# A change to a kernel

A Trainium2 kernel in raw Bass. Each change is traced through the code before it is run; then its result is given, and at the end why.

## The inputs

From the reference program:

~~~python
kernel_name = 'mk_hybrid_d1_jaxref_r4_432eb4'
~~~

The reference program's inputs, by name, type and shape:

~~~text
L0_attn_a_x: float32 [16, 512, 256]
L0_attn_a_ln1_w: float32 [256]
L0_attn_a_ln1_b: float32 [256]
L0_attn_a_ln2_w: float32 [256]
L0_attn_a_ln2_b: float32 [256]
L0_attn_a_time_decay: float32 [256]
L0_attn_a_time_first: float32 [256]
L0_attn_a_time_mix_k: float32 [1, 1, 256]
L0_attn_a_time_mix_v: float32 [1, 1, 256]
L0_attn_a_time_mix_r: float32 [1, 1, 256]
L0_attn_a_w_key: float32 [256, 256]
L0_attn_a_w_value: float32 [256, 256]
L0_attn_a_w_recept: float32 [256, 256]
L0_attn_a_w_output: float32 [256, 256]
L0_attn_a_f_time_mix_k: float32 [1, 1, 256]
L0_attn_a_f_time_mix_r: float32 [1, 1, 256]
L0_attn_a_f_w_key: float32 [256, 1024]
L0_attn_a_f_w_recept: float32 [256, 256]
L0_attn_a_f_w_value: float32 [1024, 256]
L0_attn_b_conv_w: float32 [256, 1, 4]
L0_attn_b_conv_b: float32 [256]
L0_attn_b_W_r: float32 [256, 256]
L0_attn_b_b_r: float32 [256]
L0_attn_b_W_i: float32 [256, 256]
L0_attn_b_b_i: float32 [256]
L0_attn_b_log_a: float32 [256]
L0_attn_b_W_out: float32 [256, 256]
L0_attn_b_gamma: float32 [256]
L0_ffn_scores: float32 [1024, 8]
L0_ffn_expert_weights: float32 [1024, 2]
L0_ffn_expert_indices: int32 [1024, 2]
L0_ffn_w1: float32 [8, 256, 1024]
L0_ffn_w2: float32 [8, 1024, 256]
L0_ffn_bias: float32 [256]
~~~

## The kernel

This version passes the check below. Parts that the changes do not touch are left out, as marked.

~~~python
import concourse.bass as bass
from concourse import mybir
from collections import namedtuple
from contextlib import ExitStack
F32 = mybir.dt.float32
F32R = mybir.dt.float32r
I32 = mybir.dt.int32
ALU = mybir.AluOpType
ACT = mybir.ActivationFunctionType
B, T, D = 16, 512, 256
P = 128
DC = D // P
TC = T // P
# ... lines 14 to 64 left out
RecBufs = namedtuple("RecBufs", "xc cv cv_parts rg ig aa om hs fo")
class Steps:
    def __init__(self, sem, names, runs, unit=1):
        self.sem, self.names, self.runs, self.unit = sem, names, runs, unit
    def count(self, run, name):
        return (run * len(self.names) + self.names.index(name) + 1) * self.unit
# ... lines 71 to 75 left out
    before = sum(n - n % NT <= m < n for m in MIXED)
    return PLAIN + before if n in MIXED else n % NT - before
def landed(n, part):
    return 16 * (n + 3 * sum(m < n for m in MIXED) + (2 * part if n in MIXED else 1))
def numbered(name, n):
    return [f"{name}{k}" for k in range(n)]
# ... lines 82 to 89 left out
def set_of(p):
    return int(p in SECOND_SET)
def hat_of(p):
    return 2 if p in HAT_IN_HIDDEN else int(p == HAT_IN_MIDDLE)
def hybrid_kernel(nc, x, vecs, bias_row, gamma_row, w_key, w_value, w_recept, w_output, f_w_key, f_w_recept,
                  f_w_value, w_r_t, w_i_t, w_out_t, expert_weights, expert_indices, w1, w2, out):
    ctx = ExitStack()
    with ctx:
# ... lines 98 to 101 left out
        def steps(name, names, runs):
            return Steps(sem(name), names, runs)
# ... lines 104 to 116 left out
        kw = [sb(f"kw_{part}", [P, 3, DC, D], F32R) for part in ("hi", "lo")]
        wo = sb("wo", [P, DC, D])
        fwk = [sb(f"fwk_{part}", [P, DC, FF], F32R) for part in ("hi", "lo")]
        fwr = sb("fwr", [P, DC, D])
        fwv = sb("fwv", [P, FC, D])
        gw = [sb(f"gw_{part}", [P, 2, DC, D], F32R) for part in ("hi", "lo")]
        gwo = sb("gwo", [P, DC, D])
# ... lines 124 to 173 left out
        rec_sets = [recurrence_set(space, cv_parts1), recurrence_set(timely, cv_parts2)]
# ... lines 175 to 200 left out
        def note(rows, n):
            note_at[0] += n
            return ew[0:rows, note_at[0] - n:note_at[0]]
# ... lines 204 to 214 left out
        psum = ctx.enter_context(nc.psum_tensor("psum", [P, 8, T], F32))
        bank_t = psum[:, 0:DC, :]
        rows_t = psum[:, 0:2, :].rearrange("p a (b n) -> p (a b) n", n=D)
# ... lines 218 to 241 left out
        ln1 = steps("ln1", numbered("st", TC) + numbered("ag", TC) + ["neg", "v0", "v1"], B)
        ln2 = steps("ln2", numbered("st", TC) + numbered("ag", TC) + ["neg", "v0"], B)
        ln3 = steps("ln3", numbered("st", TC) + numbered("ag", TC) + ["neg", "v0"], B)
        hat1 = steps("hat1", ["pow"] + numbered("h", TC) + ["keep"], B)
        hat2 = steps("hat2", ["pow"] + numbered("h", TC), B)
        hat3 = steps("hat3", ["pow"] + numbered("h", TC), B)
        tr_in = steps("tr_in", ["t"], B)
        tr_mid = steps("tr_mid", ["t"], B)
        tr_rec = steps("tr_rec", ["t"], B)
        ev1 = steps("ev1", numbered("e", DC), B)
        ev2 = steps("ev2", numbered("e", DC), B)
        ev3 = steps("ev3", numbered("x", DC) + numbered("c", DC), B)
        keep_y = steps("keep_y", numbered("y", TC), B)
        bias_spread = sem("bias_spread")
        plus_bias = landings("plus_bias", ["b"], B - NB)
        plus_z = landings("plus_z", ["z"], B)
        plus_bias2 = [landings(f"plus_bias2{n}", ["b"], (B - NB) // 2) for n in range(2)]
        mix1 = steps("mix1", ["d"] + numbered("k", DC) + numbered("v", DC) + numbered("r", DC), B)
        key_hi, value_hi, recept_hi = (steps(f"{name}_hi", ["hi"], B - 1) for name in ("key", "value", "recept"))
        key_lo, value_lo, recept_lo = (steps(f"{name}_lo", ["lo"], B - 1) for name in ("key", "value", "recept"))
        kvr = steps("kvr", numbered("k", DC) + numbered("v", DC) + numbered("r", DC), B)
        kvr_out = steps("kvr_out", numbered("k", DC) + numbered("v", DC) + numbered("r", DC), B)
        tops = steps("tops", ["i"] + numbered("m", DC), B)
        weight_now = steps("weight_now", numbered("q", DC), B)
        surplus = steps("surplus", numbered("d", DC), B)
        decays_in = steps("decays_in", ["below", "in"], B)
        ahead_made = sem("ahead_made")
        betas = steps("betas", numbered("b", DC), B)
        decayed = steps("decayed", ["dv"], B)
        weighted = steps("weighted", ["gv"], B)
        alphas = steps("alphas", numbered("a", DC), B)
        numerator = steps("numerator", ["num"], B)
        denominator = steps("denominator", ["den"], B)
        mixture = steps("mixture", ["gate", "out"], B)
        weight_made = steps("weight_made", ["g"], B)
        decays_out = steps("decays_out", ["dec"], B)
        inverse_made = steps("inverse_made", ["ln", "inv"], B)
        proj = steps("proj", ["o"], B)
        zsum = steps("zsum", ["z"], B)
        mix2 = steps("mix2", ["d"] + numbered("k", DC) + numbered("r", DC), B)
        mix2_hi = steps("mix2_hi", ["hi"], B)
        mix2_lo = steps("mix2_lo", ["lo"], B)
        fk = steps("fk", numbered("f", FC), B)
        relu = steps("relu", numbered("f", FC), B)
        sq = steps("sq", numbered("f", FC), B)
        fr = steps("fr", ["f"], B)
        fr_out = steps("fr_out", ["s"], B)
        fv = steps("fv", numbered("f", FC), B)
        comb = steps("comb", ["a", "g"], B)
        summed = landings("summed", ["x"], B - 1)
        summed_last = steps("summed_last", ["x"], 1)
        conv = steps("conv", [f"c{j}{c}" for j in (2, 1, 0) for c in range(DC)], B)
        conv_hi = steps("conv_hi", ["hi"], B)
        conv_lo = steps("conv_lo", ["lo"], B)
        gates = steps("gates", numbered("r", DC) + numbered("i", DC), B)
        gates_out = steps("gates_out", numbered("r", DC) + numbered("i", DC), B)
        decays_made = steps("decays_made", numbered("a", DC), B)
        root = steps("root", ["ln", "sc"], B)
        gin = steps("gin", ["in"], B)
        gin_b = steps("gin_b", ["b"], B)
        rec_na = steps("rec_na", ["na"], B - len(SQUARES))
# ... lines 303 to 309 stand in the diff
        res = landings("res", ["o"], B - 2)
        res_last = steps("res_last", ["o14", "o15"], 1)
        last_pow = steps("last_pow", ["ln", "p"], 1)
        route = steps("route", ["idx", "expert", "one", "rank", "n", "u", "p", "uf", "two", "left", "upto", "shift", "from", "at",
                                "ends", "moved", "row", "pos", "past", "past2", "second", "late", "tab", "slot"], 1)
        route_pe = steps("route_pe", ["spread", "counts", "ends", "slots", "experts"], 1)
        masks_made = sem("masks_made")
        idx_loaded = sem("idx_loaded")
        table_zeroed = sem("table_zeroed")
        table_written = sem("table_written")
        table_loaded = sem("table_loaded")
        lnf = steps("lnf", numbered("st", NCH) + numbered("ag", NCH) + ["neg", "v0"], 2)
        experts_rstd = sem("experts_rstd")
        experts_hat = steps("experts_hat", numbered("h", NCH), 2)
        xf_stored = sem("xf_stored")
        slot_loaded = [sem(f"slot_loaded{n}") for n in range(2)]
        gathered = [sem(f"gathered{n}") for n in range(2)]
        xs_t = sem("xs_t")
        xst_ready = sem("xst_ready")
        up = steps("up", ["a", "b"], 2 * NT)
        gelu = steps("gelu", ["a", "b"], 2 * NT)
        rows_up = steps("rows_up", ["a", "b"], len(MIXED))
        turned = steps("turned", ["a", "b"], len(MIXED))
        half_down = steps("half_down", ["h"], len(MIXED))
        tiles_done = sem("tiles_done")
        y_out = sem("y_out")
        y_stored = sem("y_stored")
        picks = [sem(f"picks{c}") for c in range(NCH)]
        biased = landings("biased", numbered("b", NB), 2)
        merged = steps("merged", [f"{n}{c}" for c in range(NCH) for n in ("p", "q")], 2)
        block = ctx.enter_context(nc.Block())
        def wide(ap, n):
            return ap[:].unsqueeze(1).to_broadcast([P, n, D])
        def col(name, c):
            return vec[:, COL[name] + c:COL[name] + c + 1]
        def rows_of(b):
            return xf[:, TC * b:TC * (b + 1), :] if b < NB else rows_ring[:, (b - NB) % NX]
        def load_turn(b):
            return max(b - 2, REC_TURN[ORDER.index(b - NX)] + 1 if NB + NX <= b < B else 0)
        def without_experts(p):
            return sum(b >= NB for b in ORDER[:p + 1]) - 1
        def await_bias2(eng, p):
            n = without_experts(p)
            if ORDER[p] >= NB:
                eng.wait_ge(plus_bias2[n % 2].sem, plus_bias2[n % 2].count(n // 2, "b"))
        def await_summed(eng, b):
            if b < B - 1:
                eng.wait_ge(summed.sem, summed.count(b, "x"))
            else:
                eng.wait_ge(summed_last.sem, summed_last.count(0, "x"))
        def await_apart(eng, semaphore, value):
            eng.wait_ge(semaphore, value)
            eng.sem_inc(passed, 1)
        @block.sync
        def _(sp):
# ... lines 365 to 381 left out
            for dst, src in ((wo, w_output), (fwr, f_w_recept), (fwv, f_w_value), (gwo, w_out_t)):
# ... lines 383 to 617 left out
        def _(pool):
# ... lines 619 to 740 left out
            def scaled_input(p):
                s = rec_sets[set_of(p)]
# ... lines 743 to 748 left out
            def residual(p):
# ... lines 750 to 752 left out
                pool.dma_start(rows_of(ORDER[p]).rearrange("p c d -> p (c d)"),
                               rec_sets[set_of(p)].fo.rearrange("p c d -> p (c d)"), accum_op=ALU.add).then_inc(res.sem, 16)
# ... lines 755 to 1033 left out
        def _(act):
# ... lines 1035 to 1103 left out
                act.wait_ge(fr.sem, fr.count(b, "f"))
                await_step(act, summed, b - 1, "x")
                nc.scalar.activation(sf[:].rearrange("p c d -> p (c d)"), bank_t.rearrange("p a t -> p (a t)"),
                                     ACT.Tanh, scale=0.5).then_inc(fr_out.sem, 1)
            def conv_in(p):
                s = rec_sets[set_of(p)]
                act.wait_ge(tr_rec.sem, tr_rec.count(p, "t"))
                await_step(act, gin, previous(p, set_of), "in")
                await_step(act, gates, previous(p, set_of), "i1")
                act.wait_ge(cols_made, 4 + set_of(p))
                for c in range(DC):
                    nc.scalar.activation(s.xc[:, c, 3:T + 3], bank_t[:, c, :], ACT.Copy).then_inc(ev3.sem, 1)
                for c in range(DC):
                    nc.scalar.activation(s.cv[:, c, :], bank_t[:, c, :], ACT.Identity, bias=col("conv_b", c),
                                         scale=col("conv3", c)).then_inc(ev3.sem, 1)
            def high_of_mix(b):
                await_step(act, fk, b - 1, f"f{FC - 1}")
                act.wait_ge(mix2.sem, mix2.count(b, "k1"))
                nc.scalar.activation(xfk[0][:], xfk_whole, ACT.Copy).then_inc(mix2_hi.sem, 1)
            def high_of_conv(p):
                s = rec_sets[set_of(p)]
                await_step(act, rec, previous(p, set_of), "h1")
                await_step(act, gin_b, previous(p, set_of), "b")
                act.wait_ge(conv.sem, conv.count(p, "c01"))
                nc.scalar.activation(s.cv_parts[0], s.cv[:], ACT.Copy).then_inc(conv_hi.sem, 1)
            def decay_gates_out(p):
                s = rec_sets[set_of(p)]
                await_step(act, res, previous(p, set_of), "o")
                for c in range(DC):
                    act.wait_ge(gates.sem, gates.count(p, f"r{c}"))
                    nc.scalar.activation(s.rg[:, c, :], ring[f"gr{c}"], ACT.Tanh, bias=half_b[:, c:c + 1], scale=0.5)\
                        .then_inc(gates_out.sem, 1)
            def input_gates_out(p):
                s = rec_sets[set_of(p)]
                for c in range(DC):
                    act.wait_ge(gates.sem, gates.count(p, f"i{c}"))
                    nc.scalar.activation(s.ig[:, c, :], ring[f"gi{c}"], ACT.Tanh, bias=half_b[:, DC + c:DC + c + 1],
                                         scale=0.5).then_inc(gates_out.sem, 1)
            def decays(p):
                if p == 0:
                    act.wait_ge(log_steps, LOG_STEPS)
                s = rec_sets[set_of(p)]
                act.wait_ge(gates.sem, gates.count(p, "i1"))
                for c in range(DC):
                    act.wait_ge(gates_out.sem, gates_out.count(p, f"r{c}"))
                    nc.scalar.activation(s.aa[:, c, :], s.rg[:, c, :], ACT.Exp, bias=log_a4[:, c:c + 1],
                                         scale=log_a4[:, c:c + 1]).then_inc(decays_made.sem, 1)
                if p in SQUARES:
                    for c in range(DC):
                        nc.scalar.activation(s.om[:, c, :], s.rg[:, c, :], ACT.Exp, bias=log_a8[:, c:c + 1],
                                             scale=log_a8[:, c:c + 1]).then_inc(squares.sem, 1)
            def root_of(p):
                s = rec_sets[set_of(p)]
                act.wait_ge(rec_om.sem, rec_om.count(p, "om"))
                nc.scalar.activation(s.om[:], s.om[:], ACT.Ln, scale=-0.25).then_inc(root.sem, 1)
# ... lines 1159 to 1167 stand in the diff
                        .then_inc(sumsq.sem, 1)
            def tile_columns(n):
                act.wait_ge(xs_t, n + 1)
                if n:
                    await_step(act, up, n - 1, "b")
                nc.scalar.activation(xst[:].rearrange("p a n -> p (a n)"), bank_e[:, 0:D], ACT.Copy).then_inc(xst_ready, 1)
            def rows_of_two(n, half_no):
                await_step(act, up, n, "ab"[half_no])
                nc.scalar.activation(hid_rows[half_no][:], bank_e, ACT.Copy).then_inc(rows_up.sem, 1)
            def gelu_of(n, half_no):
                if n == NT:
                    await_step(act, tr_rec, HAT_IN_HIDDEN[-1], "t")
                if n in MIXED:
                    await_step(act, turned, MIXED.index(n), "ab"[half_no])
                else:
                    await_step(act, up, n, "ab"[half_no])
                nc.scalar.activation(hidt[:, 4 * half_no:4 * half_no + 4, :].rearrange("p j n -> p (j n)"), bank_e,
                                     ACT.Gelu).then_inc(gelu.sem, 1)
            def rows_back(n):
                t = tile_of(n)
                act.wait_ge(tiles_done, n + 1)
                if n:
                    act.wait_ge(y_stored, 16 * n)
                nc.scalar.activation(ys[:], bank_e[:, 0:D], ACT.Copy).then_inc(y_out, 1)
                act.wait_ge(y_out, n + 1)
                act.dma_start(ys_rows[t * P:(t + 1) * P, :], ys[:]).then_inc(y_stored, 16)
            def turn_first():
                split_kvr_high()
                norm_in(0)
            def turn_0():
                keys_out(0)
                values_out(0)
                decay_exps(0)
                nc.scalar.preload_act_table_set(GELU_TANH)
                receptances_out(0)
                nc.scalar.preload_act_table_set(LOG_EXP)
                weight_exp(0)
                act.wait_ge(fk_loaded, 16)
                nc.scalar.activation(fwk[0][:], fwk_whole, ACT.Copy).then_inc(split_his, 1)
                inverse(0)
                act.wait_ge(gates_loaded, 32)
                nc.scalar.activation(gw[0][:], gw_whole, ACT.Copy).then_inc(split_his, 1)
                act.wait_ge(weights_loaded, 96)
                nc.scalar.mul(wo[:], wo[:], 0.5).then_inc(split_his, 1)
                norm_in(1)
                high_of_value(1)
                high_of_key(1)
                nc.scalar.mul(fwv[:], fwv[:], 0.5).then_inc(split_his, 1)
                high_of_receptance(1)
                norm_mid(0)
                keys_out(1)
                values_out(1)
            def turn_1():
                nc.scalar.preload_act_table_set(GELU_TANH)
                receptances_out(1)
# ... lines 1223 to 2065 left out
        def _(pe):
# ... lines 2067 to 2082 left out
            def rows(dst, src, w, chunks, st, tokens=range(TC)):
                for k in tokens:
                    for c in range(chunks):
                        last = nc.tensor.matmul(dst[:, k, :], src[:, c, k * P:(k + 1) * P], w[:, c, :],
                                                start=c == 0, stop=c == chunks - 1)
                last.then_inc(st.sem, 1)
# ... lines 2089 to 2123 left out
                await_step(pe, relu, b - 2, "f7")
                for c in range(DC):
                    if c:
                        pe.wait_ge(kvr_out.sem, kvr_out.count(b, "k0"))
                    columns_of(ring[f"v{c}"], b, 1, c, xv, value_parts)
            def recept_columns(b):
                if b:
                    pe.wait_ge(recept_lo.sem, recept_lo.count(b - 1, "lo"))
                else:
                    pe.wait_ge(mix1.sem, mix1.count(b, "r1"))
                for c in range(DC):
                    await_step(pe, kvr_out, b, ("k1", "v0")[c])
                    columns_of(ring[f"r{c}"], b, 2, c, xr, recept_parts)
            def outputs(b):
                if b == 0:
                    pe.wait_ge(split_his, 3)
                    pe.wait_ge(weights_loaded, 6 * 16)
                pe.wait_ge(mixture.sem, mixture.count(b, "out"))
                rows(rows_t, mixed, wo, DC, proj)
            def channel_key(b, j, gates_between=-1):
                if j == 0:
                    if b == 0:
                        pe.wait_ge(split_los, 1)
                    pe.wait_ge(mix2_lo.sem, mix2_lo.count(b, "lo"))
                if j < 3:
                    await_step(pe, kvr_out, b + 1, ("v1", "r0", "r1")[j])
                    await_step(pe, relu, b - 1, ("f5", "f6", "f7")[j])
                elif j < 5:
                    pe.wait_ge(relu.sem, relu.count(b, f"f{j - 3}"))
                else:
                    await_step(pe, gates_out, gates_between, ("r1", "i0", "i1")[j - 5])
                    await_step(pe, relu, b, ("f3", "f4", "f2")[j - 5])
                columns_split(ring[f"f{j}"], fwk, j, xfk, fk)
            def channel_value(b, j):
                pe.wait_ge(sq.sem, sq.count(b, f"f{j}"))
                if b == 0:
                    pe.wait_ge(split_his, 4)
                if j == 0:
                    await_step(pe, comb, b - 1, "g")
                for k in range(TC):
                    last = nc.tensor.matmul(rows4[:, k, :], hid[:, j % NHID, k * P:(k + 1) * P], fwv[:, j, :],
                                            start=j == 0 and k % 2 == 0, stop=j == FC - 1, skip_group_check=True)
                last.then_inc(fv.sem, 1)
            def receptances(b):
                pe.wait_ge(mix2.sem, mix2.count(b, "r1"))
                rows(rows_t, xfr, fwr, DC, fr)
            def gate_products(p, first_freed):
                if p == 0:
                    pe.wait_ge(split_los, 2)
                pe.wait_ge(conv_lo.sem, conv_lo.count(p, "lo"))
                for n, name in enumerate("ri"):
                    for c in range(DC):
                        if (n, c) != (1, 1):
                            await_step(pe, *first_freed[2 * n + c])
                        else:
                            pe.wait_ge(gates_out.sem, gates_out.count(p, "r0"))
# ... lines 2180 to 2186 stand in the diff
                    pe.wait_ge(y_out, n)
                for c in range(DC):
                    last = nc.tensor.transpose(bank_e[:, c * P:(c + 1) * P], xs[n % 2][:, c * P:(c + 1) * P], ident[:])
                last.then_inc(xs_t, 1)
            def tile_up(n, half_no):
                if half_no == 0:
                    pe.wait_ge(xst_ready, n + 1)
                    pe.wait_ge(slot_loaded[0], landed(n, 1))
                else:
                    await_step(pe, gelu, n, "a")
                for j in range(4):
                    for c in range(DC):
                        at = (4 * half_no + j) * P
                        last = nc.tensor.matmul(bank_e[:, j * P:(j + 1) * P], ew1[:, c, at:at + P], xst[:, c, :],
                                                start=c == 0, stop=c == DC - 1)
                last.then_inc(up.sem, 1)
            def tile_down(n):
                await_step(pe, gelu, n, "b")
                pe.wait_ge(slot_loaded[1], landed(n, 1))
                for j in range(FC):
                    last = nc.tensor.matmul(bank_e[:, 0:D], hidt[:, j, :], ew2[:, j, :], start=j == 0, stop=j == FC - 1)
                last.then_inc(tiles_done, 1)
            def unit_rows(x):
                return slice(x * UNIT, (x + 1) * UNIT)
            def two_up(n, half_no):
                if half_no == 0:
                    pe.wait_ge(xst_ready, n + 1)
                else:
                    await_step(pe, rows_up, MIXED.index(n), "a")
                pe.wait_ge(slot_loaded[half_no], landed(n, 1))
                for c in range(DC):
                    for x in range(2):
                        last = nc.tensor.matmul(bank_e[unit_rows(x), :], xst[:, c, unit_rows(x)], two_w1[half_no][:, x, c, :],
                                                start=c == 0, stop=c == DC - 1)
                last.then_inc(up.sem, 1)
            def two_turn(n, half_no):
                await_step(pe, rows_up, MIXED.index(n), "b")
                if half_no:
                    await_step(pe, gelu, n, "a")
                for j in range(4):
                    last = nc.tensor.transpose(bank_e[:, j * P:(j + 1) * P], hid_rows[half_no][:, j * P:(j + 1) * P], ident[:])
                last.then_inc(turned.sem, 1)
            def two_down(n):
                await_step(pe, gelu, n, "b")
                for half_no in range(2):
                    pe.wait_ge(slot_loaded[half_no], landed(n, 2))
                    for j in range(4 * half_no, 4 * half_no + 4):
                        for x in range(2):
                            last = nc.tensor.matmul(bank_e[unit_rows(x), 0:D], hidt[:, j, unit_rows(x)],
                                                    two_w2[half_no][:, x, j % 4, :], start=j == 0, stop=j == FC - 1)
                    if half_no == 0:
                        last.then_inc(half_down.sem, 1)
                last.then_inc(tiles_done, 1)
            def routing_spread():
                pe.wait_ge(masks_made, 18)
# ... lines 2242 to 3009 left out
        def _(dve):
# ... lines 3011 to 3181 left out
            def residual_mid(b):
                dve.wait_ge(proj.sem, proj.count(b, "o"))
                dve.wait_ge(keep_y.sem, keep_y.count(b, f"y{TC - 1}"))
                nc.vector.tensor_tensor(z[:], rows_t, y[:], ALU.add).then_inc(zsum.sem, 1)
# ... lines 3186 to 3189 left out
            def gated_values(b):
                dve.wait_ge(fr_out.sem, fr_out.count(b, "s"))
                dve.wait_ge(fv.sem, fv.count(b, f"f{FC - 1}"))
                for part in (slice(0, TC // 2), slice(TC // 2, TC)):
                    nc.vector.scalar_tensor_tensor(sf[:, part, :], sf[:, part, :], 1.0, rows4[:, part, :],
# ... lines 3195 to 3204 left out
                                            rstd[n][:, col0 + c:col0 + c + 1], ALU.add, ALU.mult).then_inc(st.sem, 1)
            def rows_in():
                rows_scaled(xhat[0], rows_of(0), 0, TC, hat1, 0)
            def rows_mid(b):
                await_step(dve, tr_mid, b - 1, "t")
                await_step(dve, fr, b - 1, "f")
                rows_scaled(xhat[1], z, 1, 0, hat2, b)
            def third_stats(p):
                b = ORDER[p]
                if b < NB:
                    dve.wait_ge(merged.sem, merged.count(0, f"q{TC * (b + 1) - 1}"))
                else:
                    await_summed(dve, b)
                await_step(dve, hat3, p - 1, f"h{TC - 1}")
                norm_stats(rows_of(b), 2, ln3, p, TC)
            def taps(p):
                s = rec_sets[set_of(p)]
                dve.wait_ge(ev3.sem, ev3.count(p, "c1"))
                for j in (2, 1, 0):
                    for c in range(DC):
                        if j < 2:
                            dve.wait_ge(conv.sem, conv.count(p, f"c{j + 1}{c}"))
                        nc.vector.scalar_tensor_tensor(s.cv[:, c, :], s.xc[:, c, j:j + T], col(f"conv{j}", c), s.cv[:, c, :],
                                                       ALU.mult, ALU.add).then_inc(conv.sem, 1)
            def split_taps(p):
                s = rec_sets[set_of(p)]
                await_step(dve, rec, previous(p, set_of), "h1")
                await_step(dve, gin_b, previous(p, set_of), "b")
                if p not in HI_OF_RECS:
                    dve.wait_ge(conv.sem, conv.count(p, "c01"))
                    high_part(s.cv, s.cv_parts, conv_hi)
                low_part(s.cv, s.cv_parts, p, conv_hi, conv_lo)
            def scales(p):
                s = rec_sets[set_of(p)]
                if p in SQUARES:
                    dve.wait_ge(squares.sem, squares.count(SQUARES.index(p), "q1"))
                else:
                    run = len([q for q in range(p) if q not in SQUARES])
                    dve.wait_ge(decays_made.sem, decays_made.count(p, "a1"))
                    nc.vector.tensor_tensor(s.om[:], s.aa[:], s.aa[:], ALU.mult).then_inc(rec_na.sem, 1)
                    dve.wait_ge(rec_na.sem, rec_na.count(run, "na"))
                nc.vector.tensor_scalar(s.om[:], s.om[:], -1.0, -TINY, ALU.add, ALU.min).then_inc(rec_om.sem, 1)
            def recur(p):
                s = rec_sets[set_of(p)]
                dve.wait_ge(decays_made.sem, decays_made.count(p, "a1"))
                dve.wait_ge(gin_b.sem, gin_b.count(p, "b"))
                for c in range(DC):
                    nc.vector.tensor_tensor_scan(s.hs[:, c, :], s.aa[:, c, :], s.ig[:, c, :], 0.0, ALU.mult, ALU.add)\
                        .then_inc(rec.sem, 1)
            def mean_square(p):
                dve.wait_ge(sumsq.sem, sumsq.count(p, f"s{TC - 1}"))
                nc.vector.tensor_scalar(msq[:], ssq[:], 1.0 / D, EPS_RMS, ALU.mult, ALU.add).then_inc(fin.sem, 1)
            def finish(p):
                s = rec_sets[set_of(p)]
                if p < B - 1:
# ... lines 3260 to 3266 stand in the diff
            def route_first():
                dve.wait_ge(idx_loaded, 16)
                nc.vector.tensor_copy(choice_f, choice_i.rearrange("c (p k) -> c k p", k=TOPK)).then_inc(route.sem, 1)
            def route_ranks():
                dve.wait_ge(route_pe.sem, route_pe.count(0, "spread"))
                nc.vector.tensor_copy(expert_at, bank_e[:, P:P + 1]).then_inc(route.sem, 1)
                dve.wait_ge(route.sem, route.count(0, "expert"))
                nc.vector.tensor_scalar(onehot, bank_e[:, 0:P], expert_at, None, ALU.is_equal).then_inc(route.sem, 1)
                dve.wait_ge(route.sem, route.count(0, "one"))
                nc.vector.tensor_tensor_scan(rank, ones.to_broadcast([P, P]), onehot, 0.0, ALU.mult, ALU.add)\
                    .then_inc(route.sem, 1)
            def route_counts():
                dve.wait_ge(route_pe.sem, route_pe.count(0, "counts"))
                nc.vector.tensor_scalar(nunits_i[:, 0:1], bank_e[:, P + 1:P + 2], float(UNIT - 1), None, ALU.add)\
                    .then_inc(route.sem, 1)
                dve.wait_ge(route.sem, route.count(0, "n"))
                for n, size in enumerate((UNIT, P)):
                    nc.vector.tensor_scalar(nunits_i[:, n + 1:n + 2], nunits_i[:, 0:1], size.bit_length() - 1, None,
                                            ALU.logical_shift_right).then_inc(route.sem, 1)
                dve.wait_ge(route.sem, route.count(0, "p"))
                nc.vector.tensor_copy(nunits, nunits_i[:, 1:3]).then_inc(route.sem, 1)
                dve.wait_ge(route.sem, route.count(0, "uf"))
                units, pairs = nunits[:, 0:1], nunits[:, 1:2]
                nc.vector.tensor_scalar(of_pairs[:, 0:1], pairs, 2.0, None, ALU.mult).then_inc(route.sem, 1)
                nc.vector.scalar_tensor_tensor(of_pairs[:, 1:2], pairs, -2.0, units, ALU.mult, ALU.add).then_inc(route.sem, 1)
                nc.vector.tensor_scalar(singles_shift, pairs, -2.0 * UNIT, float(UNIT * (UNITS - 1)), ALU.mult, ALU.add)\
                    .then_inc(route.sem, 1)
            def route_second():
                dve.wait_ge(route_pe.sem, route_pe.count(0, "ends"))
                nc.vector.tensor_scalar(shift, bank_e[:, P + 2:P + 3], -1.0, None, ALU.add).then_inc(route.sem, 1)
                nc.vector.scalar_tensor_tensor(single_from, nunits[:, 1:2], 2.0 * UNIT, bank_e[:, P + 3:P + 4],
                                               ALU.mult, ALU.subtract).then_inc(route.sem, 1)
                dve.wait_ge(route.sem, route.count(0, "upto"))
                nc.vector.tensor_tensor(single_at, singles_shift, bank_e[:, P + 4:P + 5], ALU.subtract).then_inc(route.sem, 1)
                nc.vector.tensor_copy(ends, bank_e[:, P + 5:P + 7]).then_inc(route.sem, 1)
                dve.wait_ge(route.sem, route.count(0, "at"))
                nc.vector.tensor_scalar(moved, rank, single_from, single_at, ALU.is_gt, ALU.mult).then_inc(route.sem, 1)
                dve.wait_ge(route.sem, route.count(0, "moved"))
                nc.vector.scalar_tensor_tensor(rank, rank, shift, moved, ALU.add, ALU.add).then_inc(route.sem, 1)
                dve.wait_ge(route.sem, route.count(0, "row"))
                nc.vector.tensor_tensor(rank, rank, onehot, ALU.mult).then_inc(route.sem, 1)
                nc.vector.tensor_scalar(past[:, 0:NUSE], unit_no, ends[:, 0:1], None, ALU.is_ge).then_inc(route.sem, 1)
                nc.vector.tensor_scalar(past[:, NUSE:2 * NUSE], unit_no, ends[:, 1:2], float(UNITS - 1), ALU.add, ALU.is_le)\
                    .then_inc(route.sem, 1)
            def route_third():
                dve.wait_ge(route_pe.sem, route_pe.count(0, "experts"))
                paired, single = bank_e[0:1, 40:40 + NUSE], bank_e[0:1, 40 + NUSE:40 + 2 * NUSE]
                nc.vector.tensor_scalar(of_second, single, float(E - 1), float(-E), ALU.min, ALU.add).then_inc(route.sem, 1)
                dve.wait_ge(route.sem, route.count(0, "second"))
                nc.vector.scalar_tensor_tensor(of_second, paired, E - 0.5, of_second, ALU.is_ge, ALU.mult).then_inc(route.sem, 1)
                dve.wait_ge(route.sem, route.count(0, "late"))
                nc.vector.tensor_tensor(table[0:1, 0:NUSE], paired, of_second, ALU.add).then_inc(route.sem, 1)
                nc.vector.tensor_copy(slot_i[:], bank_e[:, 16:16 + NCH * TOPK]).then_inc(route.sem, 1)
            def experts_norm_first(f):
                if f:
                    await_step(dve, res, ORDER.index(0), "o")
                else:
                    await_summed(dve, 0)
                for c in range(TC):
                    nc.vector.bn_stats(stats[3][:, c, :], xf[:, c, :]).then_inc(lnf.sem, 1)
            def experts_norm(f):
                if f:
                    await_step(dve, res, ORDER.index(NB - 1), "o")
                else:
                    await_summed(dve, NB - 1)
                norm_stats(xf, 3, lnf, f, NCH, TC)
            def experts_rows(f):
                dve.wait_ge(experts_rstd, f + 1)
# ... lines 3335 to 3342 stand in the diff
                        if k:
                            await_step(dve, merged, f, f"p{c}")
                        nc.vector.scalar_tensor_tensor(xf[:, c, :], picked[:, c, k, :], choice_w[:, c, k:k + 1], xf[:, c, :],
                                                       ALU.mult, ALU.add).then_inc(merged.sem, 1)
            def split_weights(n, lo, whole, hi):
                dve.wait_ge(split_his, n)
                nc.vector.tensor_tensor(lo[:], whole, hi[:].bitcast(F32), ALU.subtract).then_inc(split_los, 1)
            def gated_input(p):
                s = rec_sets[set_of(p)]
                dve.wait_ge(gates_out.sem, gates_out.count(p, "i1"))
                dve.wait_ge(conv.sem, conv.count(p, "c01"))
                nc.vector.scalar_tensor_tensor(s.ig[:], s.ig[:], 1.0, s.cv[:], ALU.add, ALU.mult).then_inc(gin.sem, 1)
            def scaled_input(p):
                s = rec_sets[set_of(p)]
                dve.wait_ge(root.sem, root.count(p, "sc"))
                dve.wait_ge(gin.sem, gin.count(p, "in"))
                nc.vector.tensor_tensor(s.ig[:], s.ig[:], s.om[:], ALU.mult).then_inc(gin_b.sem, 1)
            def residual(p):
                dve.wait_ge(fin.sem, fin.count(p, f"f{TC - 1}"))
                await_bias2(dve, p)
                nc.vector.tensor_tensor(rows_of(ORDER[p]), rows_of(ORDER[p]), rec_sets[set_of(p)].fo, ALU.add)\
                    .then_inc(res_last.sem, 1)
            def turn_first():
                stats_in(0)
                dve.wait_ge(vec_made, 3)
                exponent()
                rows_in()
                log_of_sigmoid()
                first_differences(0)
                mixed_key(0)
                mixed_value(0)
                mixed_receptance(0)
                stats_in(1)
                weights_ahead(0)
                surpluses(0)
            def turn_0():
                route_first()
                weights_decayed(0)
                split_kvr_low()
                weights_now(0)
                beta_sums(0)
                decayed_values(0)
                denominators(0)
                weighted_values(0)
                alpha_sums(0)
                numerators(0)
                gated(0)
                first_differences(1)
                mixed_key(1)
                mixed_value(1)
                residual_mid(0)
                mixed_receptance(1)
                second_stats(0)
                split_weights(1, fwk[1], fwk_whole, fwk[0])
                rows_mid(0)
# ... lines 3398 to 3493 left out
            def turn_4():
# ... lines 3495 to 3498 left out
                nc.vector.memset(rec_sets[0].xc[:, :, 0:3], 0.0).then_inc(cols_made, 1)
# ... lines 3500 to 3670 left out
            def turn_9():
# ... lines 3672 to 3690 left out
                merge(0, 0)
# ... lines 3692 to 3705 left out
                merge(0, 1)
# ... lines 3707 to 3907 left out
                channel_mix_high(14)
                gated_values(13)
                low_of_value(15)
                low_of_receptance(15)
                weights_ahead(15)
                third_stats(13)
                channel_mix_low(14)
                channel_mix_receptance(14)
                surpluses(15)
                weights_decayed(15)
                mean_square(12)
                weights_now(15)
                finish(12)
                taps(13)
                split_taps(13)
                beta_sums(15)
                decayed_values(15)
                denominators(15)
                gated_input(13)
                alpha_sums(15)
                weighted_values(15)
                numerators(15)
                gated(15)
                scales(13)
                residual_mid(15)
                second_stats(15)
            def turn_16():
                recur(13)
                second_differences(15)
                channel_mix_key(15)
                channel_mix_high(15)
                channel_mix_low(15)
                channel_mix_receptance(15)
                gated_values(14)
                third_stats(14)
                mean_square(13)
                dve.wait_ge(mixture.sem, mixture.count(B - 1, 'out'))
                nc.vector.memset(rec_sets[1].xc[:, :, 0:3], 0.0).then_inc(cols_made, 1)
                finish(13)
                taps(14)
                split_taps(14)
                scales(14)
                gated_input(14)
                scaled_input(14)
                recur(14)
                gated_values(15)
                combine_last()
                third_stats(15)
                mean_square(14)
                finish(14)
                residual(14)
                taps(15)
                split_taps(15)
                scales(15)
                gated_input(15)
# ... lines 3963 to 3972 stand in the diff
            turn_2()
            turn_3()
            turn_4()
            turn_5()
            turn_6()
            turn_7()
            turn_8()
            turn_9()
            turn_10()
            turn_11()
            turn_12()
            turn_13()
            turn_14()
            turn_15()
            turn_16()
def kernel(**inputs):
    import numpy as np
    import concourse.bacc as bacc
    from concourse.bass_utils import run_bass_kernel_spmd
    def given(name):
        return np.asarray(inputs[name])
    a, b = "L0_attn_a_", "L0_attn_b_"
    conv_w = given(b + "conv_w")
    vectors = [given(a + "ln1_w"), given(a + "ln1_b"), given(a + "ln2_w"), given(a + "ln2_b"),
               given(a + "time_decay"), given(a + "time_first"), given(a + "time_mix_k").reshape(-1),
               given(a + "time_mix_v").reshape(-1), given(a + "time_mix_r").reshape(-1),
               given(a + "f_time_mix_k").reshape(-1), given(a + "f_time_mix_r").reshape(-1),
               given(b + "conv_b"), given(b + "b_r"), given(b + "b_i"), given(b + "log_a")]
    vectors += [conv_w[:, 0, j] for j in range(4)]
    packed = np.concatenate([v.reshape(2, 128).T for v in vectors], axis=1)
    arrays = {
        "x": given(a + "x"), "vecs": packed, "bias": given("L0_ffn_bias"), "gamma": given(b + "gamma"),
        "w_key": given(a + "w_key"), "w_value": given(a + "w_value"), "w_recept": given(a + "w_recept"),
        "w_output": given(a + "w_output"), "f_w_key": given(a + "f_w_key"), "f_w_recept": given(a + "f_w_recept"),
        "f_w_value": given(a + "f_w_value"), "w_r_t": given(b + "W_r").T, "w_i_t": given(b + "W_i").T,
        "w_out_t": given(b + "W_out").T, "expert_weights": given("L0_ffn_expert_weights"),
        "expert_indices": given("L0_ffn_expert_indices"), "w1": given("L0_ffn_w1"), "w2": given("L0_ffn_w2"),
    }
    arrays = {name: np.ascontiguousarray(v) for name, v in arrays.items()}
    nc = bacc.Bacc("TRN2", target_bir_lowering=False, num_devices=1)
    args = [nc.dram_tensor("in_" + name, v.shape, mybir.dt.from_np(v.dtype), kind="ExternalInput").ap()
            for name, v in arrays.items()]
    out = nc.dram_tensor("out", (B, T, D), F32, kind="ExternalOutput").ap()
    hybrid_kernel(nc, *args, out)
    r = run_bass_kernel_spmd(nc, [{"in_" + name: v for name, v in arrays.items()}], core_ids=[0])
    return r.results[0]["out"]
~~~

## The check

Each version is built for the chip and then run in the instruction-level simulator with its race detector on. The run must end, and the outputs must be finite and agree with the reference within bounds. A version can fail by a data race, a semaphore race, a deadlock, NaN or inf, wrong values, a read of memory that it has not written, or a refusal by the build. The simulator fills memory that was never written with NaN and refuses most reads of bytes that still belong to an earlier tile.

## Change 1, to the kernel above

~~~diff
--- before.py
+++ after.py
@@ -303,7 +303,8 @@
         squares = steps("squares", numbered("q", DC), len(SQUARES))
         rec_om = steps("rec_om", ["om"], B)
         rec = steps("rec", ["h0", "h1"], B)
-        rproj = steps("rproj", ["o"], B)
+        rproj = steps("rproj", ["o"], B - 1)
+        rproj_last = steps("rproj_last", numbered("o", TC), 1)
         sumsq = steps("sumsq", numbered("s", TC), B)
         fin = steps("fin", ["ms"] + numbered("f", TC), B)
         fin_pow = steps("fin_pow", ["p"], B - 1)
@@ -1159,9 +1160,12 @@
                 act.wait_ge(root.sem, root.count(p, "ln"))
                 nc.scalar.activation(s.om[:], s.om[:], ACT.Exp, scale=0.5).then_inc(root.sem, 1)
             def sums_of_squares(p):
-                act.wait_ge(rproj.sem, rproj.count(p, "o"))
+                if p < B - 1:
+                    act.wait_ge(rproj.sem, rproj.count(p, "o"))
                 await_step(act, fin, p - 1, "ms")
                 for c in range(TC):
+                    if p == B - 1:
+                        act.wait_ge(rproj_last.sem, rproj_last.count(0, f"o{c}"))
                     if c:
                         act.wait_ge(sumsq.sem, sumsq.count(p, f"s{c - 1}"))
                     nc.scalar.activation(square[:], rows_t[:, c, :], ACT.Square, accum_out=ssq[:, c:c + 1])\
@@ -2180,7 +2184,11 @@
                         columns_split(ring[f"g{name}{c}"], [w[:, n] for w in gw], c, rec_sets[set_of(p)].cv_parts, gates)
             def rec_products(p):
                 pe.wait_ge(rec.sem, rec.count(p, "h1"))
-                rows(rows_t, rec_sets[set_of(p)].hs, gwo, DC, rproj)
+                if p < B - 1:
+                    rows(rows_t, rec_sets[set_of(p)].hs, gwo, DC, rproj)
+                else:
+                    for k in range(TC):
+                        rows(rows_t, rec_sets[set_of(p)].hs, gwo, DC, rproj_last, [k])
             def tile_in(n):
                 pe.wait_ge(gathered[n % 2], 16 * (n // 2 + 1))
                 if n:
@@ -3260,7 +3268,10 @@
                     dve.wait_ge(fin_pow.sem, fin_pow.count(p, "p"))
                 else:
                     dve.wait_ge(last_pow.sem, last_pow.count(0, "p"))
-                dve.wait_ge(rproj.sem, rproj.count(p, "o"))
+                if p < B - 1:
+                    dve.wait_ge(rproj.sem, rproj.count(p, "o"))
+                else:
+                    dve.wait_ge(rproj_last.sem, rproj_last.count(0, f"o{TC - 1}"))
                 for c in range(TC):
                     nc.vector.scalar_tensor_tensor(s.fo[:, c, :], rows_t[:, c, :], rms[:, c:c + 1], gamma[:],
                                                    ALU.mult, ALU.mult).then_inc(fin.sem, 1)
@@ -3335,8 +3346,8 @@
                 for c in range(NCH):
                     nc.vector.tensor_scalar(xfn[:, c, :], xf[:, c, :], negmean[3][:, c:c + 1], rstd[3][:, c:c + 1],
                                             ALU.add, ALU.mult).then_inc(experts_hat.sem, 1)
-            def merge(f, b):
-                for c in range(TC * b, TC * (b + 1)):
+            def merge(f, b, part=range(TC)):
+                for c in (TC * b + k for k in part):
                     dve.wait_ge(picks[c], 16 * TOPK * (f + 1))
                     await_step(dve, biased, f, f"b{b}")
                     for k in range(TOPK):
@@ -3963,10 +3974,11 @@
                 scaled_input(15)
                 recur(15)
                 merge(1, 0)
+                merge(1, 1, range(2))
                 mean_square(15)
                 finish(15)
                 residual(15)
-                merge(1, 1)
+                merge(1, 1, range(2, TC))
             turn_first()
             turn_0()
             turn_1()
~~~

### Trace

1. The diff, hunk by hunk.
 - Semaphores: `rproj` goes from `B` to `B - 1` runs. A new `rproj_last` has names o0 to o3 and one run.
 - `sums_of_squares` on ScalarE: for p = 15 the single wait becomes one wait per token chunk c, and `rows_t[:, c, :]` is read after `o{c}`.
 - `rec_products` on TensorE: for p = 15, four calls of `rows`, each with tokens `[k]`, incrementing `rproj_last`.
 - `finish` on VectorE: for p = 15 it waits for `o3` of `rproj_last`.
 - `merge`: a new argument `part`, which selects chunks of xf and `picked`.
 - The last turn: `merge(1, 1, range(2))` moves before `mean_square(15)`, and `merge(1, 1, range(2, TC))` stays last.

2. Semaphore values. `Steps.count(run, name)` gives `(run * len(names) + index + 1) * unit`. For `rproj`, p = 0 waits for 1, p = 7 for 8 and p = 14 for 15. The PE increments it once per call of `rows` for p = 0..14, so 15 increments meet 15 values. For `rproj_last`, o0 is 1, o1 is 2, o2 is 3 and o3 is 4. `last.then_inc(st.sem, 1)` stands after both loops of `rows`, so a call with `[k]` increments once, on the second matmul (c = 1) of that token chunk. Four calls give 1, 2, 3, 4. All waits are reachable, and only TensorE increments. The printed lines show no other reader of `rproj` with p = 15; users in the left-out lines cannot be checked.

3. Operands of the new products. `rows(rows_t, hs, gwo, DC, rproj_last, [k])` calls `matmul(dst[:, k, :], src[:, c, k * P:(k + 1) * P], w[:, c, :], start=c == 0, stop=c == 1)`. These are the same eight matmuls in the same order as before: k = 0 with c = 0, 1, then k = 1, and so on. Each output is 256 fp32, or 1 KiB, within a bank. The hs data is covered by `pe.wait_ge(rec.sem, rec.count(p, "h1"))`, which stands above the branch. Values and shapes are unchanged.

4. Does `start` for k = 1 disturb the finished k = 0? The Trainium skill's PSUM page says the first matmul of a group clears written-bits over the 2 KiB bank, not data. Group k = 0 has already stopped when k = 1 starts, since matmuls complete in program order. Its data survives. This closes.

5. Bank layout. `psum` is `[P, 8, T]` with T = 512 fp32, so each index of dim 1 is one 2 KiB bank. `rows_t = psum[:, 0:2, :].rearrange("p a (b n) -> p (a b) n", n=D)` with D = 256 makes chunks 0 and 1 the two halves of bank 0, and chunks 2 and 3 the halves of bank 1. All 128 partitions are used, so every quadrant is touched.

6. What orders ScalarE against TensorE for p = 15? Formerly the ACT waited for the whole of run 15, so both banks were finished. Now:
 - c = 0: the wait is `rproj_last >= 1`. The activation Square then reads bank 0, columns 0 to 255.
 - On the PE queue, `rows(..., [1])` follows `rows(..., [0])` with no wait between. Its matmuls write bank 0, columns 256 to 511, right after the increment.
 - So the read of chunk 0 and the write of chunk 1 are in the same bank and quadrants, and no semaphore orders them. The PE has no wait on `sumsq` in that loop.
 - c = 1: `rproj_last >= 2` orders the read of chunk 1 after every write of bank 0, while the PE is writing bank 1. No conflict.
 - c = 2: the wait is for 3, and the PE may be writing chunk 3 in the same bank 1. This is the same open pair again, unless the two earlier activations delay the read past the end of the PE's work.
 - c = 3: everything is written.
The bytes are disjoint in the open pairs. The question is whether disjoint bytes are enough. The PSUM page states that a TensorE write against a ScalarE read on one bank and quadrant raises `PSUM_COLLISION` even with disjoint columns, and that nothing arbitrates.

7. Could something else close that pair? `await_step(act, fin, p - 1, "ms")` waits for mean_square(14), which on the DVE queue stands before `recur(15)`, whose `h1` starts the PE. It is therefore already met and orders nothing after the chunk 1 matmuls. Waits ahead of this call on the ACT queue in the last turn are left out; none of the printed ones depends on `rproj_last >= 2`. For c = 0 the `if c:` wait is skipped. After o0, the next two matmuls stream 256 columns each, while the ACT wakes on the same increment. Unless the ACT is busy elsewhere, the two overlap, and in any case they are unordered. The suspicion stands.

8. `finish(15)`. `mean_square(15)` waits for `s3` of `sumsq`, so all ACT reads have ended, and `rproj_last >= 4` puts the reads of rows_t after every product. VectorE reads both banks with no other reader or writer shown. This closes.

9. `merge` parts. `merge(1, 1, range(2))` gives c = 4, 5, and `range(2, TC)` gives c = 6, 7. `merged` names are p0, q0, p1, q1 up to q7, per run. In-order issue on VectorE keeps the same sequence: run 1 reaches p4, q4, p5, q5 in the first call and p6 to q7 in the second. The wait `await_step(dve, merged, f, f"p{c}")` still matches. `merge(0, 1)` keeps the default range, so its c is 4..7 as before.

10. Deadlock through the earlier merge? It now waits for `picks[4]`, `picks[5]` and `biased` b1 ahead of mean_square(15). `merge(1, 0)` already waits for `picks[0]` to `picks[3]` at the same place, and the printed experts lines depend on batches 0 and 1, not on fin of p = 15. The issuers of the picks are left out, so a cycle cannot be shown. xf chunks 4 and 5 belong to batch 1, while `rows_of(ORDER[15])` and its `fo` are used by residual(15). As long as ORDER[15] is not batch 1, they do not overlap.

11. Space: one added semaphore, with no SBUF or PSUM growth. The total of semaphores cannot be formed from the printed lines.

12. Weighing. Counts, values and merge order hold. The one fault that the printed lines establish is the ScalarE read of chunk 0 in bank 0 against the TensorE write of chunk 1 in that bank, unordered and adjacent in time, with a second instance possible in bank 1. The forecast is a race report on a PSUM bank conflict at p = 15. The remaining doubt is whether the check counts disjoint columns of one bank.

Verdict before the run: it fails with a data race (chance of passing: 20 in 100).

### Result

The version failed with a data race.

~~~text
PsumBankConflict: PSUM bank conflict (core 0): Activation READ(psum) and the earlier PE WRITE(psum) both use PSUM bank 0, partitions 0-31, and nothing orders them: the earlier instruction is PE instruction #4102 and engine Activation is only synchronized with PE instructions through #4100.
Prior Instruction I-11155 :  PE Matmult out=[dt.float32@psum_set+256:[[4096, 128], [1, 256]]] in=[dt.float32@gwo_set+256:[[512, 128], [1, 256]], dt.float32@space_set+2694:[[7174, 128], [1, 128]]] start_tensor_calc=False stop_tensor_calc=True tile_size=(128, 128) tile_position=(0, 0)  update:S[rproj_last]++1
Current Instruction I-5883 : ACT Activation wait:S[rproj_last]>=1 out=[dt.float32@square_set:[[256, 128], [1, 256]], dt.float32@ssq_set:[[4, 128], [1, 1]]] in=[dt.float32@psum_set:[[4096, 128], [1, 256]], 0, 1, 0] func=ActivationFunctionType.Square  update:S[sumsq]++1
~~~

## Trying a fix

Step 6 found it: `Activation` I-5883 waits for `rproj_last` >= 1, which covers PE #4100, while PE #4102 (I-11155) writes chunk 1 at `psum_set+256`, also bank 0. Each read must wait for its bank's odd chunk; delaying the reads leaves the split products alone and also closes bank 1.

~~~diff
--- before.py
+++ after.py
@@ -1166,5 +1166,5 @@
                 for c in range(TC):
                     if p == B - 1:
-                        act.wait_ge(rproj_last.sem, rproj_last.count(0, f"o{c}"))
+                        act.wait_ge(rproj_last.sem, rproj_last.count(0, f"o{c | 1}"))
                     if c:
                         act.wait_ge(sumsq.sem, sumsq.count(p, f"s{c - 1}"))
~~~

The waits become 2, 2, 4, 4, so both chunks of a bank are written before ScalarE reads either, and bank 0 may be read while TensorE writes bank 1. All values are reached by the four increments, which come in order from one queue. No space or semaphore is added. The remaining risk is a second fault, hidden by the first, in the earlier `merge(1, 1, range(2))` or in a left-out user of `rproj`; it seems small. Chance of passing: 91 in 100.

The patched version passed the check.

The run confirms that waits of 2, 2, 4, 4 remove the conflict and that the earlier `merge` passes; the patched version was not run on a chip. The patch cures the fault and gives up only the read of an even chunk during its neighbour's write; ScalarE may still read bank 0 during bank 1's products. "Each read must wait" is too strong: TensorE could wait on `sumsq` before the odd chunk instead. `finish` needs no mending.

## Why change 1 failed

The deciding rule comes from the message and the Trainium skill's PSUM page: accesses by two engines to one bank and quadrant at the same time collide even at disjoint columns, and the hardware does not arbitrate, so something must order them. Before the change, one `rproj` wait covering all eight matmuls protected these reads. A chip would be exposed to an error and wrong reads; the failing version was not run there.

The trace in hindsight. The forecast was right. Step 6 decided it, step 5's chunk-to-bank map made it visible, and step 7 showed that no other printed wait closes it. The result settles step 12's doubt: disjoint columns of one bank do count. Step 6's exception for bank 1 does not hold as an ordering: earlier activations may delay the read of chunk 2, but a wait for 3 leaves it unordered against the write of chunk 3. That instance is absent from the patched version, where c = 2 waits for `o3`. Step 10, on a possible cycle through the picks, and step 11's semaphore total rested on left-out lines; the patched version keeps the early `merge` and the added semaphore and passed, so neither a deadlock nor a refusal by the build showed there.

To carry over. When one wait over a PSUM result is split into finer waits so that another engine reads while TensorE still writes, map each piece to its 2 KiB bank: a piece smaller than a bank can leave the reader and the next matmul in the same bank and quadrants.
